# A change to a kernel

A Trainium2 kernel in raw Bass. Each change is traced through the code before it is run; then its result is given, and at the end why.

## The inputs

From the reference program:

~~~python
kernel_name = 'mk_prb_d1_jaxref_r2_836a6c'
~~~

The reference program's inputs, by name, type and shape:

~~~text
L0_attn_x: float32 [8, 1024, 512]
L0_attn_time_decay: float32 [16, 1]
L0_attn_time_first: float32 [16, 1]
L0_attn_time_mix: float32 [1, 1, 512]
L0_attn_Wk: float32 [512, 512]
L0_attn_Wv: float32 [512, 512]
L0_attn_Wr: float32 [512, 512]
L0_attn_Wo: float32 [512, 512]
L0_ffn_weight: float32 [512, 512]
L0_ffn_ln_gamma: float32 [512]
L0_ffn_ln_beta: float32 [512]
~~~

## The kernel

This version passes the check below. Parts that the changes do not touch are left out, as marked.

~~~python
from contextlib import ExitStack
import math
import concourse.bass as bass
from concourse import mybir
F32 = mybir.dt.float32
F32R = mybir.dt.float32r
ALU = mybir.AluOpType
ACT = mybir.ActivationFunctionType
AX = mybir.AxisListType
P = 128
TILE = 512
LN_EPS = 1e-5
FFN_LN_EPS = 1e-3
FFN_EPS = 1e-5
QB = 128.0
K_CLAMP = 60.0
K_EPS = 1e-16
POOL_CHUNKS, ACT_CHUNKS = (0, 1), (2, 3)
ROUND = 1.5 * 2.0 ** 23
SLOT_KINDS = ["ffn_own0", "ffn_other0", "mix_own1", "ffn_own1", "ffn_other1", "mix_next0"]
SLOTS = [(kind, ch) for kind in SLOT_KINDS for ch in range(4)]
SLOT_KINDS_B = ["ffn_other0", "ffn_own0", "mix_own1", "ffn_other1", "ffn_own1", "mix_next0"]
SLOTS_B = [(kind, ch) for kind in SLOT_KINDS_B for ch in range(4)]
STATS_ORDER = ["other0", "own1", "other1", "next0"]
FFN_AFTER = {4: "other0", 9: "own0", 16: "other1", 21: "own1"}
FFN_TILES = ["other0", "own0", "other1", "own1"]
RING = 4
BANK_USES = {"A": ["attn0", "attn1"],
             "B": ["other0", "attn0", "other1", "attn1"]}
ATTN0_AFTER = 12
def mixed_decay_kernel(nc, x, constants, weights, Wf, out):
    B, T, C = x.shape
    CH = C // P
    Q = TILE // P
    HALF = B // 2
    assert (CH, Q, T // TILE, 2 * HALF) == (4, 4, 2, B)
    CHUNKS = 2 * CH
    GROUPS = 3 * CHUNKS
    x_t = x.rearrange("b (t q p) c -> b t p q c", q=Q, p=P)
    out_t = out.rearrange("b (t q p) c -> b t p q c", q=Q, p=P)
    scratch = nc.dram_tensor("attn_scratch", (HALF, T, C), F32, kind="Internal").ap()
    scratch_t = scratch.rearrange("b (t q p) c -> b t p q c", q=Q, p=P)
    ffn_in = nc.dram_tensor("ffn_input", (B, 2, CH, P, TILE), F32, kind="Internal").ap()
    inv_row = nc.dram_tensor("mix_over_ffn", (HALF, 2, TILE), F32, kind="Internal").ap()
    with ExitStack() as ctx:
        def sb(name, shape, dt=F32, align=32):
            return ctx.enter_context(nc.sbuf_tensor(name, shape, dt, align_bytes=align))
        def sem(name):
            return ctx.enter_context(nc.semaphore(name))
        bnst = sb("bn_stats", [P, Q, 6])
        mv = sb("mean_var", [P, 2, Q, 2])
        st = sb("stat_work", [P, 6, Q])
        own = sb("own_stats", [P, 2, 4, Q])
        names = ["k", "v", "r", "o"]
        WH = {n: sb(f"w{n}_hi", [P, CH, C], F32R) for n in names}
        WL = {n: sb(f"w{n}_lo", [P, CH, C], F32R) for n in names}
        WQ = sb("w_ternary", [P, CH, C], F32R)
        X = [sb(f"x{t}", [P, Q, C]) for t in range(2)]
        XN = sb("normed", [P, Q, C])
        ZA = sb("other", [P, Q, C])
        ZB = sb("parked", [P, Q, C])
        U = sb("evacuated", [P, RING, TILE])
        WS = sb("shifted_part", [P, 2, TILE])
        XH = [sb(f"xm_hi{t}", [P, CH, TILE], F32R) for t in range(2)]
        XL = [sb(f"xm_lo{t}", [P, CH, TILE], F32R) for t in range(2)]
        AH = sb("ffn_hi", [P, CH, TILE], F32R)
        AL = sb("ffn_lo", [P, CH, TILE], F32R)
        KV = sb("k_and_kv", [P, 2, 2, TILE])
        E = sb("gate", [P, 2, TILE])
        RH = sb("rwkv_hi", [P, CH, TILE], F32R)
        RL = sb("rwkv_lo", [P, CH, TILE], F32R)
        BC = sb("mix_over_ffn_row", [P, TILE])
        S = sb("scans", [P, 2, TILE + 1])
        PLAIN = ZB
        ident = sb("ident", [P, P], F32, 64)
        cst = sb("constants", [P, 5 * CH])
        tmx, gam, bet, decay, first = (cst[:, i * CH:(i + 1) * CH] for i in range(5))
# ... lines 78 to 80 left out
        half_neg = sb("minus_half", [P, Q])
        half_pos = sb("half", [P, Q])
        inv = sb("mix_over_ffn_stat", [P, 2, Q])
        gamb = sb("gamma_beta", [P, CH])
        betb = sb("beta_beta", [P, CH])
        oth = sb("other_stats", [P, 4, Q])
        am = sb("absmax", [P, 4 * CH])
# ... lines 88 to 92 left out
        KVR = ctx.enter_context(nc.psum_tensor("kvr", [P, 3, TILE], F32))
        OUT = ctx.enter_context(nc.psum_tensor("out_banks", [P, Q, C], F32))
        TB = ctx.enter_context(nc.psum_tensor("transposed", [P, TILE], F32))
# ... lines 96 to 100 left out
        s_plain = [sem(f"plain_input_stored{ch}") for ch in range(CH)]
        s_inv = [sem(f"row_stored{t}") for t in range(2)]
        s_bc = sem("row_loaded")
        s_mix = sem("mix_input_loaded")
        s_fld = [sem(f"ffn_input_loaded{ch}") for ch in range(CH)]
        s_park = sem("parked_loaded")
        s_parkst = sem("parked_stored")
# ... lines 108 to 110 left out
        pe_t = sem("pe_slots")
# ... lines 112 to 117 left out
        act_xn = sem("act_normed")
# ... lines 119 to 124 left out
        act_u = sem("act_evacuated")
        act_h = sem("act_hi")
        act_c = sem("act_constants")
        dve_c = sem("dve_constants")
        dve_w = sem("dve_w_lo")
        dve_q = sem("dve_quantise")
        dve_min = sem("dve_k_clamped")
# ... lines 132 to 137 left out
        dve_x = sem("dve_mixed_or_clipped")
        dve_lo = sem("dve_lo")
# ... lines 140 to 145 left out
        pool_step = sem("pool_steps")
        pool_inv = sem("pool_row")
        pool_v = sem("pool_mix_input")
        dve_past = sem("dve_past_wait")
        pool_past = sem("pool_past_wait")
        pool_xn = sem("pool_normed")
        pool_za = sem("pool_other_normed")
        pool_sum = sem("pool_weight_sum")
        pool_max = sem("pool_gamma")
        STEPS, MIX_STEPS, OTHER_STEPS = 9, 3, 3
        CREDIT = 1
        BANKS = 4
        def slots_before(b, ph, n):
            return n if ph == "P" else CH + len(SLOTS) * b + n
        def ffn_stores_before(b, n):
            return 2 * b + sum(kind.startswith("ffn_own") for kind, _ in SLOTS[n % RING:n:RING])
        def mixes_before(b, n):
            return 2 * CH * (b - HALF) + sum(kind.startswith("mix") for kind, _ in SLOTS_B[:n])
        def splits_before(b, ph, n):
            if ph == "P":
                return n
            if ph == "A":
                return CH + 2 * CH * b + sum(kind.startswith("mix") for kind, _ in SLOTS[:n])
            return CH + 2 * CH * HALF + len(SLOTS) * (b - HALF) + n
        def is_split(ph, n):
            return ph != "A" or SLOTS[n][0].startswith("mix")
        def slot_of(ph, n):
            return ("mix_next0", n) if ph == "P" else (SLOTS_B if ph == "B" else SLOTS)[n]
        def first_slot(kind, ph="A"):
            return (SLOTS_B if ph == "B" else SLOTS).index((kind, 0))
        def normed_count(b, ph, kind):
            if ph == "A":
                return 4 * b + [k for k in SLOT_KINDS if "other" not in k].index(kind) + 1
            return 4 * HALF + 2 * (b - HALF) + ["mix_own1", "mix_next0"].index(kind) + 1
        def stats_number(b, ph, tile):
            if ph == "A":
                return 4 * b + STATS_ORDER.index(tile) + 1
            return 4 * HALF + 2 * (b - HALF) + ["own1", "next0"].index(tile) + 1
        def stats_place(ph, tile):
            return stats_number(0 if ph == "A" else HALF, ph, tile) % 2
        def steps_before(i, ph):
            return STEPS * i if ph == "A" else STEPS * 4 * HALF + MIX_STEPS * (i - 4 * HALF)
        def bank_use(b, ph, what):
            before = Q * BANK_USES[ph].index(what)
            if ph == "A":
                return 2 * Q * b + before
            return 2 * Q * HALF + 4 * Q * (b - HALF) + before
        def slot_ahead(g, is_last):
            return None if is_last and SLOTS[g][0] == "mix_next0" else g
        def ahead_of_part2(n):
            return n is not None and (n + 1 == len(SLOTS) or "mix" in SLOTS[n][0] or "mix" in SLOTS[n + 1][0])
        def shifted(ph, n):
            if ph == "A":
                return (WS[:, 0, :], WS[:, 1, :], BC[:, :], WS[:, 0, :])[n % CH]
            return E[:, n % 2, :] if ph == "P" and n > 1 else WS[:, n % 2, :]
        first_banks = [TB[:, :]] + [KVR[:, i, :] for i in range(3)]
        def slot_bank(ph, n):
            if ph == "P":
                return first_banks[n]
            return OUT[:, Q - 1, :] if (n % 2 == 0) == (n > ATTN0_AFTER) else TB[:, :]
        RAW = {"k": ZB[:, :, :], "v": X[1][:, :, :], "r": KV[:, :, :, :].rearrange("p a b n -> p (a b) n"),
# ... lines 207 to 209 left out
        def _(sp):
            def load_weight(n):
                i = names.index(n)
                sp.dma_start(RAW[n], weights[i].rearrange("(i p) c -> p i c", p=P)).then_inc(s_w[i], 16)
# ... lines 214 to 218 left out
            sp.dma_start(ZA[:, :, :], x_t[HALF, 0]).then_inc(s_oth, 16)
            sp.wait_ge(dve_w, CH)
            load_weight("o")
            sp.wait_ge(dve_w, 2 * CH)
            sp.dma_start(X[1][:, :, :], x_t[0, 1]).then_inc(s_x[1], 16)
            def store_ffn_input(b, n):
                kind, ch = SLOTS[n]
                bb = b + HALF if "other" in kind else b
                sp.wait_ge(act_u, slots_before(b, "A", n) + 1)
                if "other" in kind:
                    sp.dma_start(ffn_in[bb, int(kind[-1]), ch], PLAIN[:, ch, :]).then_inc(s_plain[ch], 16)
                else:
                    sp.dma_start(ffn_in[bb, int(kind[-1]), ch], U[:, n % RING, :]).then_inc(s_fst[n % RING], 16)
            def store_row(b, t):
                sp.wait_ge(pool_inv, 2 * b + t + 1)
                sp.dma_start(inv_row[b, t].rearrange("(q p) -> p q", p=P), inv[:, t, :],
                             allow_slow_non_contiguous=True).then_inc(s_inv[t], 16)
            def load_mix_input(b, t):
                sp.dma_start(XN[:, :, :], ffn_in[b, t].rearrange("c p n -> p c n")).then_inc(s_mix, 16)
                sp.dma_start(BC[:, :], inv_row[b - HALF, t].rearrange("(o n) -> o n", o=1)
                             .to_broadcast([P, TILE])).then_inc(s_bc, 16)
            def batch_a(b, is_last=False):
                for n in range(7):
                    store_ffn_input(b, n)
                sp.wait_ge(pe_t, slots_before(b, "A", first_slot("ffn_other0") + CH))
                sp.dma_start(ZA[:, :, :], x_t[b + HALF, 1]).then_inc(s_oth, 16)
                store_ffn_input(b, 7)
                store_row(b, 0)
                store_ffn_input(b, 12)
                sp.wait_ge(dve_out, BANKS + bank_use(b, "A", "attn0") + Q)
                sp.dma_start(scratch_t[b, 0], X[0][:, :, :]).then_inc(s_xst[0], 16)
                store_ffn_input(b, 13)
                sp.wait_ge(s_xst[0], 16 * b + 16)
                sp.dma_start(X[0][:, :, :], x_t[b + 1, 0]).then_inc(s_x[0], 16)
                for n in range(14, 19):
                    store_ffn_input(b, n)
                if not is_last:
                    sp.wait_ge(pe_t, slots_before(b, "A", first_slot("ffn_other1") + CH))
                    sp.dma_start(ZA[:, :, :], x_t[b + HALF + 1, 0]).then_inc(s_oth, 16)
                store_ffn_input(b, 19)
                store_row(b, 1)
                if is_last:
                    for r in range(RING):
                        sp.wait_ge(s_fst[r], 16 * 2 * HALF)
                        sp.wait_ge(s_plain[r], 16 * 2 * HALF)
                    sp.dma_start(ZB[:, :, :], Wf.rearrange("(i p) c -> p i c", p=P)).then_inc(s_w[4], 16)
                    for t in range(2):
                        sp.wait_ge(s_inv[t], 16 * HALF + 16)
                    sp.wait_ge(pe_t, slots_before(b, "A", first_slot("ffn_other1") + CH))
                    for ch in range(CH):
                        sp.dma_start(ZA[:, ch, :], ffn_in[0, 0, ch]).then_inc(s_fld[ch], 16)
                    sp.wait_ge(pe_t, slots_before(b, "A", len(SLOTS)))
                    sp.wait_ge(dve_x, splits_before(b, "A", len(SLOTS)) - 1)
                    load_mix_input(HALF, 1)
                sp.wait_ge(dve_out, BANKS + bank_use(b, "A", "attn1") + Q)
                sp.dma_start(scratch_t[b, 1], X[1][:, :, :]).then_inc(s_xst[1], 16)
                if is_last:
                    for ch in range(CH):
                        load_ffn_input(HALF, "own0", ch)
                        if ch == 0:
                            load_parked()
                sp.wait_ge(s_xst[1], 16 * b + 16)
                sp.dma_start(X[1][:, :, :], x_t[b + 1, 1]).then_inc(s_x[1], 16)
# ... lines 282 to 339 left out
        def _(pe):
# ... lines 341 to 343 left out
            def transpose_slot(b, ph, n, src):
# ... lines 345 to 349 left out
                last.then_inc(pe_t, 1)
            pe.wait_ge(pool_id, 2)
            for normed in (pool_xn, act_xn):
                pe.wait_ge(normed, CREDIT)
            for m in range(CH):
                transpose_slot(0, "P", m, XN)
            pe.wait_ge(dve_w, CH)
            pe.wait_ge(dve_x, 2)
            def slot(b, ph, n):
                kind, ch = slot_of(ph, n)
                pe.wait_ge(act_u, slots_before(b, ph, n) - (n not in (0, ATTN0_AFTER + 1)))
                if n == 1:
                    pe.wait_ge(dve_out, BANKS + bank_use(b, ph, "attn0"))
                if n == ATTN0_AFTER + 2:
                    pe.wait_ge(dve_out, BANKS + bank_use(b, ph, "attn1"))
                if n % CH == 0:
                    if "other" in kind:
                        for normed in (pool_za, act_za):
                            pe.wait_ge(normed, 2 * b + int(kind[-1]) + 1)
                    else:
                        for normed in (pool_xn, act_xn):
# ... lines 371 to 410 left out
                own_tile = what.startswith("own")
                first_bank = bank_use(b, "B", f"attn{what[-1]}" if own_tile else what)
# ... lines 413 to 427 left out
            def batch(b, ph, is_last=False, is_first=False):
                for g in range(GROUPS):
                    n = slot_ahead(g, is_last)
                    if ph == "B":
                        n = None
                    late = g == ATTN0_AFTER or (is_first and g < 2 * CH)
                    if late and n is not None:
                        project(b, ph, g)
                        slot(b, ph, n)
                    else:
                        if n is not None:
                            slot(b, ph, n)
                        project(b, ph, g)
                    if ph == "B" and g in FFN_AFTER:
                        ffn_out(b, FFN_AFTER[g])
                    if g == ATTN0_AFTER:
                        attn_out(b, ph, 0)
                attn_out(b, ph, 1)
# ... lines 446 to 452 left out
        def _(act):
            nc.scalar.preload_act_table_set("natural_log_exp_and_others")
            act.sem_inc(act_k, CREDIT)
            act.sem_inc(act_r, CREDIT)
            def evacuate(b, ph, n):
                kind, ch = slot_of(ph, n)
                bank = slot_bank(ph, n)
                m = slots_before(b, ph, n)
                mix = kind.startswith("mix")
                if ph != "B":
                    act.wait_ge(pe_t, m + 1)
                act.wait_ge(dve_lo, m + 1)
                if mix and ph != "P":
                    act.wait_ge(dve_x, splits_before(b, ph, n) - (1 if ph == "B" else 2 if n % CH else 0))
                r = n % RING
                if ph == "A":
                    act.wait_ge(s_fst[r], 16 * ffn_stores_before(b, n))
                if mix and ph == "B":
                    act.wait_ge(pool_v, mixes_before(b, n) + 1)
                    nc.scalar.activation(WS[:, n % 2, :], U[:, r, :], ACT.Copy,
                                         scale=tmx1[:, ch:ch + 1]).then_inc(act_u, 1)
                elif mix:
                    if ph != "P":
                        nc.scalar.activation(U[:, r, :], bank, ACT.Copy, scale=tmx[:, ch:ch + 1])
                    nc.scalar.activation(shifted(ph, n), bank, ACT.Copy,
                                         scale=tmx1[:, ch:ch + 1]).then_inc(act_u, 1)
                elif ph == "A":
                    if "other" in kind:
                        act.wait_ge(dve_w, 4 * CH)
                        act.wait_ge(s_plain[ch], 16 * (2 * b + int(kind[-1])))
                        nc.scalar.activation(PLAIN[:, ch, :], bank, ACT.Copy)
                    nc.scalar.activation(U[:, r, :], bank, ACT.Identity, bias=bet[:, ch:ch + 1],
                                         scale=gam[:, ch:ch + 1]).then_inc(act_u, 1)
                else:
                    act.wait_ge(s_fld[ch], 16 * (CH * (b - HALF) + FFN_TILES.index(kind[4:]) + 1))
                    if "other" in kind:
                        nc.scalar.activation(U[:, r, :], ZA[:, ch, :], ACT.Copy,
                                             scale=sc[:, 2:3]).then_inc(act_u, 1)
                    else:
                        nc.scalar.activation(U[:, r, :], ZA[:, ch, :], ACT.Identity, bias=betb[:, ch:ch + 1],
                                             scale=gamb[:, ch:ch + 1]).then_inc(act_u, 1)
            def high_part(b, ph, n):
                kind, ch = slot_of(ph, n)
                if not is_split(ph, n):
                    return
                act.wait_ge(dve_x, splits_before(b, ph, n) + 1)
                if kind.startswith("mix"):
                    t = int(kind[-1])
                    if kind == "mix_own1":
                        act.wait_ge(pe_g, CREDIT + GROUPS * b)
                    elif ph != "P":
                        act.wait_ge(pe_g, CREDIT + GROUPS * b + GROUPS // 2)
                    dst = XH[t][:, ch, :]
                else:
                    t = kind[-1]
                    if kind.startswith("ffn_own") and ch == CH - 1:
                        act.wait_ge(pe_out, bank_use(b, ph, f"other{t}") + Q)
                    else:
                        before = {"ffn_other0": 0, "ffn_own0": CH, "ffn_other1": 2 * CH - 1,
                                  "ffn_own1": 3 * CH - 1}[kind]
                        act.wait_ge(pe_ah, (4 * CH - 2) * (b - HALF) + before + ch + 1)
                    dst = AH[:, ch, :]
                nc.scalar.activation(dst, U[:, n % RING, :], ACT.Copy).then_inc(act_h, 1)
            def normalise(b, ph, kind):
                t = int(kind[-1])
                if "other" in kind:
                    tile, dst, src, stats = f"other{t}", ZA, ZA, oth
                else:
                    tile, dst, src, stats = ("own1" if t else "next0"), XN, X[t], own[:, t]
                ffn = kind.startswith("ffn")
                i = 4 * b if kind == "ffn_own0" else stats_number(b, ph, tile)
                act.wait_ge(pool_step, STEPS + steps_before(i, ph) + (OTHER_STEPS if "other" in kind else STEPS if ffn else MIX_STEPS))
                for q in ACT_CHUNKS:
                    last = nc.scalar.activation(dst[:, q, :], src[:, q, :], ACT.Identity,
                                                bias=stats[:, 2 * ffn + 1, q:q + 1],
                                                scale=stats[:, 2 * ffn, q:q + 1])
                last.then_inc(act_za if "other" in kind else act_xn, 1)
            NORMALISE_AT = {2: "ffn_other0", 6: "mix_own1", 14: "ffn_other1", 18: "mix_next0"}
            def weight_hi(n):
                act.wait_ge(s_w[names.index(n)], 16)
                for ch in range(CH):
                    nc.scalar.activation(WH[n][:, ch, :], RAW[n][:, ch, :], ACT.Copy).then_inc(hi_w[n], 1)
# ... lines 535 to 547 left out
                evacuate(0, "P", m)
            for m in range(CH):
                high_part(0, "P", m)
            act.wait_ge(pool_step, STEPS + STEPS)
            for q in ACT_CHUNKS:
                last = nc.scalar.activation(XN[:, q, :], X[0][:, q, :], ACT.Identity,
                                            bias=own[:, 0, 3, q:q + 1], scale=own[:, 0, 2, q:q + 1])
            last.then_inc(act_xn, 1)
            weight_hi("r")
            act.wait_ge(dve_w, 3 * CH)
            def exp_k(b, c):
                act.wait_ge(pe_g, CREDIT + GROUPS * b + 3 * c + 1)
                act.wait_ge(dve_rl, CHUNKS * b + c + 1)
                nc.scalar.activation(KV[:, c % 2, 0, :], KVR[:, 0, :], ACT.Exp).then_inc(act_k, 1)
            def exp_r(b, c):
                act.wait_ge(pe_g, CREDIT + GROUPS * b + 3 * c + 3)
                nc.scalar.activation(E[:, c % 2, :], KVR[:, 2, :], ACT.Exp, scale=-1.0).then_inc(act_r, 1)
                act.wait_ge(act_r, CREDIT + CHUNKS * b + c + 1)
                nc.scalar.activation(E[:, c % 2, :], E[:, c % 2, :], ACT.Ln, bias=one_c[:, :]).then_inc(act_le, 1)
# ... lines 567 to 585 left out
            def batch(b, ph, is_last=False, last_a=False):
                last = None
                for g in range(GROUPS):
                    c, m = divmod(g, 3)
                    n = slot_ahead(g, is_last)
                    part1_first = ahead_of_part2(n)
                    if part1_first:
                        evacuate(b, ph, n)
                    hurry = ph == "A" and g == GROUPS - 1
                    wait_one = ph == "A" and g == ATTN0_AFTER - 3
                    if ph == "A" and g == ATTN0_AFTER - 2:
                        high_part(b, ph, last - 1)
                    if last is not None and not hurry and not wait_one:
                        high_part(b, ph, last)
                    if n is not None and not part1_first:
                        evacuate(b, ph, n)
                    last = n
                    if ph == "A" and g in NORMALISE_AT:
                        normalise(b, ph, NORMALISE_AT[g])
                    if m == 0:
                        exp_k(b, c)
                        if c:
                            ln_sums(b, c - 1)
                            if c == CH:
                                quotient(b, c - 1)
                                rwkv_hi(b, ph, c - 1)
                    elif m == 1 and c and c != CH:
                        quotient(b, c - 1)
                    elif m == 2:
                        if c and c != CH and not hurry:
                            rwkv_hi(b, ph, c - 1)
                        if g == ATTN0_AFTER - 1:
                            high_part(b, ph, last)
                            last = None
                            if ph == "A":
                                normalise(b, ph, "ffn_own1")
                        exp_r(b, c)
                ln_sums(b, CHUNKS - 1)
                if ph == "A":
                    rwkv_hi(b, ph, CHUNKS - 2)
                elif last is not None:
                    high_part(b, ph, last)
                quotient(b, CHUNKS - 1)
                rwkv_hi(b, ph, CHUNKS - 1)
                if ph == "A":
                    for n in (len(SLOTS) - 2, len(SLOTS) - 1):
                        high_part(b, ph, n)
                if last_a:
                    act.wait_ge(dve_q, 3)
                    for i in range(CH):
                        nc.scalar.activation(WQ[:, i, :], ZB[:, i, :], ACT.Sign,
                                             bias=round_c[:, :]).then_inc(act_q, 1)
                elif ph == "A":
                    normalise(b + 1, ph, "ffn_own0")
            with act.Fori(0, HALF - 1) as b:
                batch(b, "A")
            batch(HALF - 1, "A", last_a=True)
# ... lines 643 to 647 left out
        def _(dve):
            V = nc.vector
# ... lines 650 to 678 left out
                if tile == "next0":
# ... lines 680 to 683 left out
                elif tile == "own1":
# ... lines 685 to 802 left out
            def add_out(b, ph, what, banks=None):
                use = bank_use(b, ph, what)
                t = int(what[-1])
                if what.startswith("attn"):
                    tile = X[t]
                    for normed in (pool_xn, act_xn):
                        dve.wait_ge(normed, CREDIT + (4 * HALF if ph == "B" else normed_count(b, ph, f"ffn_own{t}")))
                    if ph == "B":
                        dve.wait_ge(s_x[t], 16 * (b + t))
                else:
# ... lines 813 to 817 left out
            STATS_AT = {4: "own1", 16: "next0"}
            ADDS_AT = {5: [("other0", [0])], 6: [("other0", [1])], 7: [("other0", [2, 3])],
# ... lines 820 to 913 left out
            tile_stats(0, "A", "other0", False)
# ... lines 915 to 922 left out
        def _(pool):
            G = nc.gpsimd
            pool.sem_inc(pool_step, STEPS)
            for t in range(2):
                pool.sem_inc(s_inv[t], 16)
            G.memset(ident[:, :], 0.0).then_inc(pool_id, 1)
            pool.wait_ge(pool_id, 1)
            G.affine_select(out=ident[:, :], in_=ident[:, :], compare_op=ALU.not_equal, fill=1.0, base=0,
                            pattern=[[-1, P]], channel_multiplier=1).then_inc(pool_id, 1)
            def step(i, ph, k, instruction):
                instruction.then_inc(pool_step, 1)
                pool.wait_ge(pool_step, STEPS + steps_before(i, ph) + k)
                pool.sem_inc(pool_past, 1)
            def mix_scale(i, ph, r, dst):
                mean, var = mv[:, r, :, 0], mv[:, r, :, 1]
                pool.wait_ge(dve_mv, i + 1)
                pool.sem_inc(pool_past, 1)
                G.tensor_scalar(st[:, 5, :], mean, -1.0, 0.0, ALU.mult, ALU.add)
                step(i, ph, 1, G.tensor_scalar(st[:, 0, :], var, 1.0, LN_EPS, ALU.mult, ALU.add))
                step(i, ph, 2, G.tensor_tensor(dst[:, 0, :], st[:, 0, :], half_neg[:, :], ALU.pow))
                step(i, ph, 3, G.tensor_tensor(dst[:, 1, :], st[:, 5, :], dst[:, 0, :], ALU.mult))
            def ffn_scale(i, r, dst):
                var = mv[:, r, :, 1]
                step(i, "A", 4, G.tensor_tensor(st[:, 1, :], var, dst[:, 0, :], ALU.mult))
                step(i, "A", 5, G.tensor_tensor(st[:, 2, :], st[:, 1, :], dst[:, 0, :], ALU.mult))
                step(i, "A", 6, G.tensor_scalar(st[:, 3, :], st[:, 2, :], 1.0, FFN_LN_EPS, ALU.mult, ALU.add))
                step(i, "A", 7, G.tensor_tensor(st[:, 4, :], st[:, 3, :], half_neg[:, :], ALU.pow))
                step(i, "A", 8, G.tensor_tensor(dst[:, 2, :], st[:, 4, :], dst[:, 0, :], ALU.mult))
                step(i, "A", STEPS, G.tensor_tensor(dst[:, 3, :], st[:, 5, :], dst[:, 2, :], ALU.mult))
            def normalise(dst, src, stats, ffn, done, chunks=POOL_CHUNKS):
                pool.sem_inc(pool_past, 1)
                for q in chunks:
                    last = G.tensor_scalar(dst[:, q, :], src[:, q, :], stats[:, 2 * ffn, q:q + 1],
                                           stats[:, 2 * ffn + 1, q:q + 1], ALU.mult, ALU.add)
                last.then_inc(done, 1)
            pool.wait_ge(dve_c, 1)
            mix_scale(0, "A", 0, own[:, 0])
            normalise(XN, X[0], own[:, 0], 0, pool_xn)
            ffn_scale(0, 0, own[:, 0])
            pool.wait_ge(pe_t, CH)
            normalise(XN, X[0], own[:, 0], 1, pool_xn)
            pool.wait_ge(s_w[1], 16)
            for ch in range(CH):
                G.tensor_copy(WH["v"][:, ch, :], RAW["v"][:, ch, :]).then_inc(hi_w["v"], 1)
            pool.wait_ge(s_w[3], 16)
            for ch in range(CH):
                G.tensor_copy(WH["o"][:, ch, :], RAW["o"][:, ch, :]).then_inc(hi_w["o"], 1)
            def call(b, tile):
                return stats_number(b, "A", tile), stats_place("A", tile)
            def mix_call(b, ph, tile):
                return stats_number(b, ph, tile), ph, stats_place(ph, tile)
            def other(b, tile):
                i, r = call(b, tile)
                t = int(tile[-1])
                mean, var = mv[:, r, :, 0], mv[:, r, :, 1]
                pool.wait_ge(dve_mv, i + 1)
                pool.sem_inc(pool_past, 1)
                G.tensor_scalar(st[:, 5, :], mean, -1.0, 0.0, ALU.mult, ALU.add)
                step(i, "A", 1, G.tensor_scalar(st[:, 0, :], var, 1.0 + FFN_LN_EPS, LN_EPS * FFN_LN_EPS, ALU.mult,
                                                ALU.add))
                step(i, "A", 2, G.tensor_tensor(oth[:, 2, :], st[:, 0, :], half_neg[:, :], ALU.pow))
                step(i, "A", OTHER_STEPS, G.tensor_tensor(oth[:, 3, :], st[:, 5, :], oth[:, 2, :], ALU.mult))
                normalise(ZA, ZA, oth, 1, pool_za)
                step(i, "A", 4, G.tensor_scalar(st[:, 1, :], var, 1.0, LN_EPS, ALU.mult, ALU.add))
                step(i, "A", 5, G.tensor_tensor(st[:, 2, :], st[:, 1, :], half_neg[:, :], ALU.pow))
                step(i, "A", 6, G.tensor_tensor(st[:, 3, :], st[:, 0, :], half_pos[:, :], ALU.pow))
                pool.wait_ge(s_inv[t], 16 * b + 16)
                G.tensor_tensor(inv[:, t, :], st[:, 3, :], st[:, 2, :], ALU.mult).then_inc(pool_inv, 1)
                pool.sem_inc(pool_step, STEPS - 6)
            def batch_a(b, is_last=False):
                mix_scale(*mix_call(b, "A", "own1"), own[:, 1])
                pool.wait_ge(pe_t, slots_before(b, "A", first_slot("ffn_own0") + CH))
                normalise(XN, X[1], own[:, 1], 0, pool_xn)
                ffn_scale(*call(b, "own1"), own[:, 1])
                pool.wait_ge(pe_t, slots_before(b, "A", first_slot("mix_own1") + CH))
                normalise(XN, X[1], own[:, 1], 1, pool_xn)
                other(b, "other1")
                mix_scale(*mix_call(b, "A", "next0"), own[:, 0])
                pool.wait_ge(pe_t, slots_before(b, "A", first_slot("ffn_own1") + CH))
                normalise(XN, X[0], own[:, 0], 0, pool_xn)
                if not is_last:
                    ffn_scale(*call(b, "next0"), own[:, 0])
                    pool.wait_ge(pe_t, slots_before(b, "A", len(SLOTS)))
                    normalise(XN, X[0], own[:, 0], 1, pool_xn)
                    other(b + 1, "other0")
            def mix_input(b, n):
                kind, ch = SLOTS_B[n]
                tile = 2 * (b - HALF) + (kind == "mix_next0") + 1
                if ch == 0:
                    pool.wait_ge(s_mix, 16 * tile)
                    pool.wait_ge(s_bc, 16 * tile)
                pool.wait_ge(dve_lo, slots_before(b, "B", n) + 1)
                G.tensor_tensor(U[:, n % RING, :], XN[:, ch, :], BC[:, :], ALU.mult).then_inc(pool_v, 1)
# ... lines 1016 to 1030 left out
_X, _WEIGHTS, _FFN = "L0_attn_x", ["L0_attn_Wk", "L0_attn_Wv", "L0_attn_Wr", "L0_attn_Wo"], "L0_ffn_weight"
def kernel(**inputs):
# ... lines 1033 to 1037 left out
    C = x.shape[2]
# ... lines 1039 to 1047 left out
    args = [nc.dram_tensor(n, a.shape, mybir.dt.from_np(a.dtype), kind="ExternalInput").ap()
            for n, a in arrays.items()]
    result = nc.dram_tensor("out", x.shape, F32, kind="ExternalOutput").ap()
# ... lines 1051 to 1054 left out
~~~

## The check

Each version is built for the chip and then run in the instruction-level simulator with its race detector on. The run must end, and the outputs must be finite and agree with the reference within bounds. A version can fail by a data race, a semaphore race, a deadlock, NaN or inf, wrong values, a read of memory that it has not written, or a refusal by the build. The simulator fills memory that was never written with NaN and refuses most reads of bytes that still belong to an earlier tile. The race detector takes semaphore waits and drains, with what follows from them, as order. Queue order serves between TensorE's matmuls and transposes, except in the row-tile case below; on another engine it does not order a compute instruction's write after an earlier compute instruction's read, whatever the distance. It also counts as data races, when nothing orders them, two engines on one PSUM bank and 32-partition quadrant, reads included; two matmuls from different row tiles of one tiling mode into one bank and quadrant; and two Pool instructions in which different Q7 cores both read or both write the same 16 partitions, the cores being counted from each operand's start partition. A wait on an engine's compute instruction covers its earlier compute instructions. Most reads of SBUF or PSUM bytes last written under another tensor's name are refused, padding included.

## Change 1, to the kernel above

~~~diff
--- before.py
+++ after.py
@@ -25,6 +25,7 @@
 FFN_AFTER = {4: "other0", 9: "own0", 16: "other1", 21: "own1"}
 FFN_TILES = ["other0", "own0", "other1", "own1"]
 RING = 4
+FFN_ROOM = 176640
 BANK_USES = {"A": ["attn0", "attn1"],
              "B": ["other0", "attn0", "other1", "attn1"]}
 ATTN0_AFTER = 12
@@ -42,6 +43,7 @@
     scratch_t = scratch.rearrange("b (t q p) c -> b t p q c", q=Q, p=P)
     ffn_in = nc.dram_tensor("ffn_input", (B, 2, CH, P, TILE), F32, kind="Internal").ap()
     inv_row = nc.dram_tensor("mix_over_ffn", (HALF, 2, TILE), F32, kind="Internal").ap()
+    ratio_row = nc.dram_tensor("ffn_over_mix", (HALF, 2, TILE), F32, kind="Internal").ap()
     with ExitStack() as ctx:
         def sb(name, shape, dt=F32, align=32):
             return ctx.enter_context(nc.sbuf_tensor(name, shape, dt, align_bytes=align))
@@ -65,6 +67,8 @@
         XL = [sb(f"xm_lo{t}", [P, CH, TILE], F32R) for t in range(2)]
         AH = sb("ffn_hi", [P, CH, TILE], F32R)
         AL = sb("ffn_lo", [P, CH, TILE], F32R)
+        Y = nc.alloc_sbuf_tensor_at("own_normed", [P, CH, TILE], F32, offset=FFN_ROOM)
+        RROW = nc.alloc_sbuf_tensor_at("ffn_over_mix_rows", [P, 2, TILE], F32, offset=FFN_ROOM + 4 * CH * TILE)
         KV = sb("k_and_kv", [P, 2, 2, TILE])
         E = sb("gate", [P, 2, TILE])
         RH = sb("rwkv_hi", [P, CH, TILE], F32R)
@@ -81,6 +85,7 @@
         half_neg = sb("minus_half", [P, Q])
         half_pos = sb("half", [P, Q])
         inv = sb("mix_over_ffn_stat", [P, 2, Q])
+        ratio = sb("ffn_over_mix_stat", [P, 2, Q])
         gamb = sb("gamma_beta", [P, CH])
         betb = sb("beta_beta", [P, CH])
         oth = sb("other_stats", [P, 4, Q])
@@ -101,6 +106,8 @@
         s_plain = [sem(f"plain_input_stored{ch}") for ch in range(CH)]
         s_inv = [sem(f"row_stored{t}") for t in range(2)]
         s_bc = sem("row_loaded")
+        s_ratio = [sem(f"ratio_row_stored{t}") for t in range(2)]
+        s_rrow = [sem(f"ratio_row_loaded{t}") for t in range(2)]
         s_mix = sem("mix_input_loaded")
         s_fld = [sem(f"ffn_input_loaded{ch}") for ch in range(CH)]
         s_park = sem("parked_loaded")
@@ -125,6 +132,7 @@
         act_u = sem("act_evacuated")
         act_h = sem("act_hi")
         act_c = sem("act_constants")
+        act_first = sem("act_first_own_copied")
         dve_c = sem("dve_constants")
         dve_w = sem("dve_w_lo")
         dve_q = sem("dve_quantise")
@@ -146,17 +154,28 @@
         pool_step = sem("pool_steps")
         pool_inv = sem("pool_row")
         pool_v = sem("pool_mix_input")
+        pool_ratio = sem("pool_ratio_row")
+        pool_z = sem("pool_own_ffn_input")
         dve_past = sem("dve_past_wait")
         pool_past = sem("pool_past_wait")
         pool_xn = sem("pool_normed")
         pool_za = sem("pool_other_normed")
         pool_sum = sem("pool_weight_sum")
         pool_max = sem("pool_gamma")
-        STEPS, MIX_STEPS, OTHER_STEPS = 9, 3, 3
+        STEPS, MIX_STEPS, OTHER_STEPS = 7, 3, 3
         CREDIT = 1
         BANKS = 4
         def slots_before(b, ph, n):
             return n if ph == "P" else CH + len(SLOTS) * b + n
+        def is_virtual(n):
+            return SLOTS[n][0].startswith("ffn_own")
+        def pe_slots_before(b, ph, n):
+            if ph == "P":
+                return n
+            per_batch = sum(not is_virtual(k) for k in range(len(SLOTS)))
+            return CH + per_batch * b + sum(not is_virtual(k) for k in range(n))
+        def virtual_before(b, n):
+            return 2 * CH * b + sum(is_virtual(k) for k in range(n))
         def ffn_stores_before(b, n):
             return 2 * b + sum(kind.startswith("ffn_own") for kind, _ in SLOTS[n % RING:n:RING])
         def mixes_before(b, n):
@@ -175,8 +194,8 @@
             return (SLOTS_B if ph == "B" else SLOTS).index((kind, 0))
         def normed_count(b, ph, kind):
             if ph == "A":
-                return 4 * b + [k for k in SLOT_KINDS if "other" not in k].index(kind) + 1
-            return 4 * HALF + 2 * (b - HALF) + ["mix_own1", "mix_next0"].index(kind) + 1
+                return 2 * b + ["mix_own1", "mix_next0"].index(kind) + 1
+            return 2 * HALF
         def stats_number(b, ph, tile):
             if ph == "A":
                 return 4 * b + STATS_ORDER.index(tile) + 1
@@ -198,7 +217,7 @@
             if ph == "A":
                 return (WS[:, 0, :], WS[:, 1, :], BC[:, :], WS[:, 0, :])[n % CH]
             return E[:, n % 2, :] if ph == "P" and n > 1 else WS[:, n % 2, :]
-        first_banks = [TB[:, :]] + [KVR[:, i, :] for i in range(3)]
+        first_banks = [OUT[:, q, :] for q in range(Q)]
         def slot_bank(ph, n):
             if ph == "P":
                 return first_banks[n]
@@ -219,8 +238,14 @@
             sp.dma_start(ZA[:, :, :], x_t[HALF, 0]).then_inc(s_oth, 16)
             sp.wait_ge(dve_w, CH)
             load_weight("o")
+            sp.wait_ge(pool_ratio, 1)
+            sp.dma_start(ratio_row[0, 0].rearrange("(q p) -> p q", p=P), ratio[:, 0, :],
+                         allow_slow_non_contiguous=True).then_inc(s_ratio[0], 16)
             sp.wait_ge(dve_w, 2 * CH)
             sp.dma_start(X[1][:, :, :], x_t[0, 1]).then_inc(s_x[1], 16)
+            sp.wait_ge(s_ratio[0], 16)
+            sp.dma_start(RROW[:, 0, :], ratio_row[0, 0].rearrange("(o n) -> o n", o=1)
+                         .to_broadcast([P, TILE])).then_inc(s_rrow[0], 16)
             def store_ffn_input(b, n):
                 kind, ch = SLOTS[n]
                 bb = b + HALF if "other" in kind else b
@@ -233,6 +258,15 @@
                 sp.wait_ge(pool_inv, 2 * b + t + 1)
                 sp.dma_start(inv_row[b, t].rearrange("(q p) -> p q", p=P), inv[:, t, :],
                              allow_slow_non_contiguous=True).then_inc(s_inv[t], 16)
+            def store_ratio(b, t):
+                sp.wait_ge(pool_ratio, 2 * b + t + 1)
+                sp.dma_start(ratio_row[b, t].rearrange("(q p) -> p q", p=P), ratio[:, t, :],
+                             allow_slow_non_contiguous=True).then_inc(s_ratio[t], 16)
+            def load_ratio(b, t, reader_done):
+                sp.wait_ge(s_ratio[t], 16 * b + 16)
+                sp.wait_ge(pool_z, reader_done)
+                sp.dma_start(RROW[:, t, :], ratio_row[b, t].rearrange("(o n) -> o n", o=1)
+                             .to_broadcast([P, TILE])).then_inc(s_rrow[t], 16)
             def load_mix_input(b, t):
                 sp.dma_start(XN[:, :, :], ffn_in[b, t].rearrange("c p n -> p c n")).then_inc(s_mix, 16)
                 sp.dma_start(BC[:, :], inv_row[b - HALF, t].rearrange("(o n) -> o n", o=1)
@@ -240,23 +274,30 @@
             def batch_a(b, is_last=False):
                 for n in range(7):
                     store_ffn_input(b, n)
-                sp.wait_ge(pe_t, slots_before(b, "A", first_slot("ffn_other0") + CH))
+                sp.wait_ge(pe_t, pe_slots_before(b, "A", first_slot("ffn_other0") + CH))
                 sp.dma_start(ZA[:, :, :], x_t[b + HALF, 1]).then_inc(s_oth, 16)
                 store_ffn_input(b, 7)
                 store_row(b, 0)
+                store_ratio(b, 1)
+                load_ratio(b, 1, virtual_before(b, CH))
                 store_ffn_input(b, 12)
                 sp.wait_ge(dve_out, BANKS + bank_use(b, "A", "attn0") + Q)
                 sp.dma_start(scratch_t[b, 0], X[0][:, :, :]).then_inc(s_xst[0], 16)
                 store_ffn_input(b, 13)
                 sp.wait_ge(s_xst[0], 16 * b + 16)
                 sp.dma_start(X[0][:, :, :], x_t[b + 1, 0]).then_inc(s_x[0], 16)
-                for n in range(14, 19):
+                for n in range(14, 18):
                     store_ffn_input(b, n)
                 if not is_last:
-                    sp.wait_ge(pe_t, slots_before(b, "A", first_slot("ffn_other1") + CH))
+                    store_ratio(b + 1, 0)
+                store_ffn_input(b, 18)
+                if not is_last:
+                    sp.wait_ge(pe_t, pe_slots_before(b, "A", first_slot("ffn_other1") + CH))
                     sp.dma_start(ZA[:, :, :], x_t[b + HALF + 1, 0]).then_inc(s_oth, 16)
                 store_ffn_input(b, 19)
                 store_row(b, 1)
+                if not is_last:
+                    load_ratio(b + 1, 0, virtual_before(b, len(SLOTS)))
                 if is_last:
                     for r in range(RING):
                         sp.wait_ge(s_fst[r], 16 * 2 * HALF)
@@ -264,10 +305,10 @@
                     sp.dma_start(ZB[:, :, :], Wf.rearrange("(i p) c -> p i c", p=P)).then_inc(s_w[4], 16)
                     for t in range(2):
                         sp.wait_ge(s_inv[t], 16 * HALF + 16)
-                    sp.wait_ge(pe_t, slots_before(b, "A", first_slot("ffn_other1") + CH))
+                    sp.wait_ge(pe_t, pe_slots_before(b, "A", first_slot("ffn_other1") + CH))
                     for ch in range(CH):
                         sp.dma_start(ZA[:, ch, :], ffn_in[0, 0, ch]).then_inc(s_fld[ch], 16)
-                    sp.wait_ge(pe_t, slots_before(b, "A", len(SLOTS)))
+                    sp.wait_ge(pe_t, pe_slots_before(b, "A", len(SLOTS)))
                     sp.wait_ge(dve_x, splits_before(b, "A", len(SLOTS)) - 1)
                     load_mix_input(HALF, 1)
                 sp.wait_ge(dve_out, BANKS + bank_use(b, "A", "attn1") + Q)
@@ -354,13 +395,12 @@
             for m in range(CH):
                 transpose_slot(0, "P", m, XN)
             pe.wait_ge(dve_w, CH)
-            pe.wait_ge(dve_x, 2)
             def slot(b, ph, n):
                 kind, ch = slot_of(ph, n)
-                pe.wait_ge(act_u, slots_before(b, ph, n) - (n not in (0, ATTN0_AFTER + 1)))
-                if n == 1:
+                pe.wait_ge(act_u, slots_before(b, ph, {4: 0, 5: 0, 16: 12, 17: 12}.get(n, n - 1)))
+                if n == 5:
                     pe.wait_ge(dve_out, BANKS + bank_use(b, ph, "attn0"))
-                if n == ATTN0_AFTER + 2:
+                if n == 16:
                     pe.wait_ge(dve_out, BANKS + bank_use(b, ph, "attn1"))
                 if n % CH == 0:
                     if "other" in kind:
@@ -428,7 +468,7 @@
             def batch(b, ph, is_last=False, is_first=False):
                 for g in range(GROUPS):
                     n = slot_ahead(g, is_last)
-                    if ph == "B":
+                    if ph == "B" or n is not None and is_virtual(n):
                         n = None
                     late = g == ATTN0_AFTER or (is_first and g < 2 * CH)
                     if late and n is not None:
@@ -454,13 +494,16 @@
             nc.scalar.preload_act_table_set("natural_log_exp_and_others")
             act.sem_inc(act_k, CREDIT)
             act.sem_inc(act_r, CREDIT)
-            def evacuate(b, ph, n):
+            def evacuate(b, ph, n, copy_own=True):
                 kind, ch = slot_of(ph, n)
                 bank = slot_bank(ph, n)
                 m = slots_before(b, ph, n)
                 mix = kind.startswith("mix")
-                if ph != "B":
-                    act.wait_ge(pe_t, m + 1)
+                virtual = ph == "A" and is_virtual(n)
+                if virtual:
+                    act.wait_ge(pool_z, virtual_before(b, n) + 1)
+                elif ph != "B":
+                    act.wait_ge(pe_t, pe_slots_before(b, ph, n) + 1)
                 act.wait_ge(dve_lo, m + 1)
                 if mix and ph != "P":
                     act.wait_ge(dve_x, splits_before(b, ph, n) - (1 if ph == "B" else 2 if n % CH else 0))
@@ -473,6 +516,8 @@
                                          scale=tmx1[:, ch:ch + 1]).then_inc(act_u, 1)
                 elif mix:
                     if ph != "P":
+                        if copy_own:
+                            nc.scalar.activation(Y[:, ch, :], bank, ACT.Copy)
                         nc.scalar.activation(U[:, r, :], bank, ACT.Copy, scale=tmx[:, ch:ch + 1])
                     nc.scalar.activation(shifted(ph, n), bank, ACT.Copy,
                                          scale=tmx1[:, ch:ch + 1]).then_inc(act_u, 1)
@@ -481,7 +526,8 @@
                         act.wait_ge(dve_w, 4 * CH)
                         act.wait_ge(s_plain[ch], 16 * (2 * b + int(kind[-1])))
                         nc.scalar.activation(PLAIN[:, ch, :], bank, ACT.Copy)
-                    nc.scalar.activation(U[:, r, :], bank, ACT.Identity, bias=bet[:, ch:ch + 1],
+                    nc.scalar.activation(U[:, r, :], U[:, r, :] if virtual else bank, ACT.Identity,
+                                         bias=bet[:, ch:ch + 1],
                                          scale=gam[:, ch:ch + 1]).then_inc(act_u, 1)
                 else:
                     act.wait_ge(s_fld[ch], 16 * (CH * (b - HALF) + FFN_TILES.index(kind[4:]) + 1))
@@ -520,8 +566,8 @@
                 else:
                     tile, dst, src, stats = ("own1" if t else "next0"), XN, X[t], own[:, t]
                 ffn = kind.startswith("ffn")
-                i = 4 * b if kind == "ffn_own0" else stats_number(b, ph, tile)
-                act.wait_ge(pool_step, STEPS + steps_before(i, ph) + (OTHER_STEPS if "other" in kind else STEPS if ffn else MIX_STEPS))
+                i = stats_number(b, ph, tile)
+                act.wait_ge(pool_step, STEPS + steps_before(i, ph) + (OTHER_STEPS if "other" in kind else MIX_STEPS))
                 for q in ACT_CHUNKS:
                     last = nc.scalar.activation(dst[:, q, :], src[:, q, :], ACT.Identity,
                                                 bias=stats[:, 2 * ffn + 1, q:q + 1],
@@ -548,12 +594,10 @@
                 evacuate(0, "P", m)
             for m in range(CH):
                 high_part(0, "P", m)
-            act.wait_ge(pool_step, STEPS + STEPS)
-            for q in ACT_CHUNKS:
-                last = nc.scalar.activation(XN[:, q, :], X[0][:, q, :], ACT.Identity,
-                                            bias=own[:, 0, 3, q:q + 1], scale=own[:, 0, 2, q:q + 1])
-            last.then_inc(act_xn, 1)
             weight_hi("r")
+            for ch in range(CH):
+                last = nc.scalar.activation(Y[:, ch, :], first_banks[ch], ACT.Copy)
+            last.then_inc(act_first, 1)
             act.wait_ge(dve_w, 3 * CH)
             def exp_k(b, c):
                 act.wait_ge(pe_g, CREDIT + GROUPS * b + 3 * c + 1)
@@ -589,8 +633,9 @@
                     c, m = divmod(g, 3)
                     n = slot_ahead(g, is_last)
                     part1_first = ahead_of_part2(n)
+                    keep = not (last_a and n is not None and SLOTS[n][0] == "mix_next0")
                     if part1_first:
-                        evacuate(b, ph, n)
+                        evacuate(b, ph, n, keep)
                     hurry = ph == "A" and g == GROUPS - 1
                     wait_one = ph == "A" and g == ATTN0_AFTER - 3
                     if ph == "A" and g == ATTN0_AFTER - 2:
@@ -598,7 +643,7 @@
                     if last is not None and not hurry and not wait_one:
                         high_part(b, ph, last)
                     if n is not None and not part1_first:
-                        evacuate(b, ph, n)
+                        evacuate(b, ph, n, keep)
                     last = n
                     if ph == "A" and g in NORMALISE_AT:
                         normalise(b, ph, NORMALISE_AT[g])
@@ -617,8 +662,6 @@
                         if g == ATTN0_AFTER - 1:
                             high_part(b, ph, last)
                             last = None
-                            if ph == "A":
-                                normalise(b, ph, "ffn_own1")
                         exp_r(b, c)
                 ln_sums(b, CHUNKS - 1)
                 if ph == "A":
@@ -635,8 +678,6 @@
                     for i in range(CH):
                         nc.scalar.activation(WQ[:, i, :], ZB[:, i, :], ACT.Sign,
                                              bias=round_c[:, :]).then_inc(act_q, 1)
-                elif ph == "A":
-                    normalise(b + 1, ph, "ffn_own0")
             with act.Fori(0, HALF - 1) as b:
                 batch(b, "A")
             batch(HALF - 1, "A", last_a=True)
@@ -806,7 +847,7 @@
                 if what.startswith("attn"):
                     tile = X[t]
                     for normed in (pool_xn, act_xn):
-                        dve.wait_ge(normed, CREDIT + (4 * HALF if ph == "B" else normed_count(b, ph, f"ffn_own{t}")))
+                        dve.wait_ge(normed, CREDIT + (2 * HALF if ph == "B" else 2 * b + t))
                     if ph == "B":
                         dve.wait_ge(s_x[t], 16 * (b + t))
                 else:
@@ -925,6 +966,7 @@
             pool.sem_inc(pool_step, STEPS)
             for t in range(2):
                 pool.sem_inc(s_inv[t], 16)
+                pool.sem_inc(s_ratio[t], 16)
             G.memset(ident[:, :], 0.0).then_inc(pool_id, 1)
             pool.wait_ge(pool_id, 1)
             G.affine_select(out=ident[:, :], in_=ident[:, :], compare_op=ALU.not_equal, fill=1.0, base=0,
@@ -941,14 +983,15 @@
                 step(i, ph, 1, G.tensor_scalar(st[:, 0, :], var, 1.0, LN_EPS, ALU.mult, ALU.add))
                 step(i, ph, 2, G.tensor_tensor(dst[:, 0, :], st[:, 0, :], half_neg[:, :], ALU.pow))
                 step(i, ph, 3, G.tensor_tensor(dst[:, 1, :], st[:, 5, :], dst[:, 0, :], ALU.mult))
-            def ffn_scale(i, r, dst):
+            def ffn_scale(i, r, dst, b, t):
                 var = mv[:, r, :, 1]
                 step(i, "A", 4, G.tensor_tensor(st[:, 1, :], var, dst[:, 0, :], ALU.mult))
                 step(i, "A", 5, G.tensor_tensor(st[:, 2, :], st[:, 1, :], dst[:, 0, :], ALU.mult))
                 step(i, "A", 6, G.tensor_scalar(st[:, 3, :], st[:, 2, :], 1.0, FFN_LN_EPS, ALU.mult, ALU.add))
-                step(i, "A", 7, G.tensor_tensor(st[:, 4, :], st[:, 3, :], half_neg[:, :], ALU.pow))
-                step(i, "A", 8, G.tensor_tensor(dst[:, 2, :], st[:, 4, :], dst[:, 0, :], ALU.mult))
-                step(i, "A", STEPS, G.tensor_tensor(dst[:, 3, :], st[:, 5, :], dst[:, 2, :], ALU.mult))
+                pool.wait_ge(s_ratio[t], 16 * b + 16)
+                pool.sem_inc(pool_past, 1)
+                step(i, "A", STEPS, G.tensor_tensor(ratio[:, t, :], st[:, 3, :], half_neg[:, :], ALU.pow))
+                pool.sem_inc(pool_ratio, 1)
             def normalise(dst, src, stats, ffn, done, chunks=POOL_CHUNKS):
                 pool.sem_inc(pool_past, 1)
                 for q in chunks:
@@ -958,9 +1001,7 @@
             pool.wait_ge(dve_c, 1)
             mix_scale(0, "A", 0, own[:, 0])
             normalise(XN, X[0], own[:, 0], 0, pool_xn)
-            ffn_scale(0, 0, own[:, 0])
-            pool.wait_ge(pe_t, CH)
-            normalise(XN, X[0], own[:, 0], 1, pool_xn)
+            ffn_scale(0, 0, own[:, 0], 0, 0)
             pool.wait_ge(s_w[1], 16)
             for ch in range(CH):
                 G.tensor_copy(WH["v"][:, ch, :], RAW["v"][:, ch, :]).then_inc(hi_w["v"], 1)
@@ -990,21 +1031,34 @@
                 G.tensor_tensor(inv[:, t, :], st[:, 3, :], st[:, 2, :], ALU.mult).then_inc(pool_inv, 1)
                 pool.sem_inc(pool_step, STEPS - 6)
             def batch_a(b, is_last=False):
+                for ch in range(CH):
+                    own_ffn_input(b, first_slot("ffn_own0") + ch)
                 mix_scale(*mix_call(b, "A", "own1"), own[:, 1])
-                pool.wait_ge(pe_t, slots_before(b, "A", first_slot("ffn_own0") + CH))
+                pool.wait_ge(pe_t, pe_slots_before(b, "A", 0))
                 normalise(XN, X[1], own[:, 1], 0, pool_xn)
-                ffn_scale(*call(b, "own1"), own[:, 1])
-                pool.wait_ge(pe_t, slots_before(b, "A", first_slot("mix_own1") + CH))
-                normalise(XN, X[1], own[:, 1], 1, pool_xn)
+                ffn_scale(*call(b, "own1"), own[:, 1], b, 1)
+                for ch in range(2):
+                    own_ffn_input(b, first_slot("ffn_own1") + ch)
                 other(b, "other1")
+                for ch in range(2, CH):
+                    own_ffn_input(b, first_slot("ffn_own1") + ch)
                 mix_scale(*mix_call(b, "A", "next0"), own[:, 0])
-                pool.wait_ge(pe_t, slots_before(b, "A", first_slot("ffn_own1") + CH))
+                pool.wait_ge(pe_t, pe_slots_before(b, "A", first_slot("ffn_own1")))
                 normalise(XN, X[0], own[:, 0], 0, pool_xn)
                 if not is_last:
-                    ffn_scale(*call(b, "next0"), own[:, 0])
-                    pool.wait_ge(pe_t, slots_before(b, "A", len(SLOTS)))
-                    normalise(XN, X[0], own[:, 0], 1, pool_xn)
+                    ffn_scale(*call(b, "next0"), own[:, 0], b + 1, 0)
                     other(b + 1, "other0")
+            def own_ffn_input(b, n):
+                kind, ch = SLOTS[n]
+                t = int(kind[-1])
+                pool.wait_ge(s_rrow[t], 16 * b + 16)
+                pool.wait_ge(dve_lo, slots_before(b, "A", n) + 1)
+                if t:
+                    pool.wait_ge(act_u, slots_before(b, "A", first_slot("mix_own1") + ch) + 1)
+                else:
+                    pool.wait_ge(act_first, 1)
+                    pool.wait_ge(act_u, slots_before(b, "A", first_slot("mix_next0") + ch - len(SLOTS)) + 1)
+                G.tensor_tensor(U[:, n % RING, :], Y[:, ch, :], RROW[:, t, :], ALU.mult).then_inc(pool_z, 1)
             def mix_input(b, n):
                 kind, ch = SLOTS_B[n]
                 tile = 2 * (b - HALF) + (kind == "mix_next0") + 1
~~~

### Trace

1. Hunks in order.
- `FFN_ROOM`, `ratio_row`: a fixed SBUF offset, and a DRAM tensor (HALF, 2, 512).
- `Y` (8192 B per partition), `RROW` (4096 B) at fixed offsets; `ratio` (32 B).
- Semaphores `s_ratio[2]`, `s_rrow[2]`, `act_first`, `pool_ratio`, `pool_z`; `STEPS` 9 to 7.
- `is_virtual`, `pe_slots_before`, `virtual_before`; `normed_count` changed.
- `first_banks` becomes the four `OUT` banks.
- SP: ratio stores and row loads, before and inside the loop.
- PE: own-FFN slots skipped, waits renumbered.
- ACT: `Y` copies, virtual evacuation from `U`, own FFN normalises removed.
- DVE: `add_out` normed thresholds.
- Pool: credits on `s_ratio`, shorter `ffn_scale`, `own_ffn_input`.

2. Placement. The named tensors before `AH` add up to 96+64+96+128 = 384, four hi and four lo weights 65536, `WQ` 8192, `X` 16384, `XN`, `ZA`, `ZB`, `U` 32768, `WS` 4096, `XH` and `XL` 32768. The total is 160128. With 16384 B below and 128 B more, `AH` would start at 176640, exactly `FFN_ROOM`; `Y` then covers `AH`, and `RROW` the first half of `AL`. With a base of only 128 B it would cover `KV` and `E` instead. The allocator's base is not printed, so this stays open. The name points to `AH`/`AL`, which the printed splits write only in phase B. `Y` and `RROW` are then written under their own names before their reads, by ACT and by DMA.

3. Step counts. `ffn_scale` now issues steps 4, 5, 6 and `STEPS` = 7, and `mix_scale` gives 3, so 7 in all. `other` gives 6 plus `pool.sem_inc(pool_step, STEPS - 6)` = 1, so 7. The last batch's `next0` gives 3, and `steps_before(4*HALF+1, "B")` is 28·HALF + 3. The counts agree.

4. PE counts. Slots 0-3 and 12-15 are virtual, so 16 real slots per batch. For b=0, `pe_slots_before` of slot 4 is 4, of slot 8 is 8, of slot 16 is 12, of slot 24 is 20. Pool's wait before `next0` asks for `pe_slots_before(0, "A", 12)` = 12, which is after `mix_own1`'s four transposes have read `XN`. The reuse of `XN` is ordered.

5. `OUT` as first banks. Could PE slot 5 write `OUT[:, 3]` while ACT still copies it into `Y`? Its `act_u` wait reaches only the P evacuations, and `Y` is copied after those. Slot 4, however, waits `act_za` ≥ 1, which ACT raises in `normalise` at g=2, later in its own stream than the `Y` copies. A wait on an engine's compute instruction covers its earlier compute instructions, so the bank is free. `own_ffn_input` waits `act_first` ≥ 1 before reading `Y`.

6. Ratio semaphores. Pool begins with `pool.sem_inc(s_ratio[t], 16)`, a credit of 16. `ffn_scale` waits `s_ratio[t]` ≥ 16·b+16 before writing `ratio[:, t, :]`. For b=0 that is the credit alone; for b=1 it is the credit plus store 0. As a guard for reusing `ratio` this is right: stores 0 to b-1 have read it.

7. Does the load of the row use the same count? At the start SP waits `pool_ratio` ≥ 1 and starts the store from `ratio[:, 0, :]` to `ratio_row[0, 0]` with `then_inc(s_ratio[0], 16)`. It then waits `dve_w` ≥ 8, loads `X[1]`, runs `sp.wait_ge(s_ratio[0], 16)` and starts the `RROW[:, 0, :]` load from `ratio_row[0, 0]`. The credit has already brought `s_ratio[0]` to 16; the store brings it to 32. The credit precedes `pool_ratio` in Pool's stream, so on every schedule the wait at 16 is already met when the store is issued. It does not show that the store landed.

8. Could another line order the two DMAs? `dve_w` ≥ 8 comes from the weight split, which in the printed lines depends on the weight loads and `hi_w`, not on this store. Pool's next wait that needs store 0 of t=0 is `ffn_scale(..., b + 1, 0)` at 32, much later. Both DMAs are on SP's queue, but the Trainium skill's DMA page says that a DMA reading what an earlier one wrote may see stale data even on the same queue; only the full completion count orders them. The DRAM write and DRAM read of `ratio_row[0, 0]` are therefore unordered.

9. Loop trips. For b=0, `store_ratio(0, 1)` takes `s_ratio[1]` from 16 to 32, and `load_ratio(0, 1, 4)` waits 16·0+16 = 16. Its `pool_z` ≥ 4 means that slots 0-3 were multiplied, not that the store finished. For b=1 the store takes it from 32 to 48 and the wait asks 32, one store short. For t=0, `store_ratio(1, 0)` takes `s_ratio[0]` from 32 to 48 and `load_ratio(1, 0, 8)` waits 32. The last batch has the same gap for t=1. The existing rows differ: `s_inv[t]` is awaited at 16·HALF+16, credit plus all stores, before the phase B loads.

10. Could it be a semaphore race instead? The credit is fixed before each store, so the threshold is met by a definite earlier increment. The fault is ordering of memory. Stale or unwritten row bytes would be a consequence that depends on timing; the 1 MiB `X[1]` load and the wait on `dve_w` make the store likely to land first in the first case.

11. Remaining places. Pool's `own_ffn_input` takes its two inputs and output all in SBUF, legal for Pool. Slots 0-3 need `s_rrow[0]` ≥ 16 for b=0, the single prologue load; b=1 needs 32, from `load_ratio(1, 0, ...)`. Slots 12-13 need `s_rrow[1]` ≥ 16, whose load waits only for slots 0-3 on Pool, which come earlier. No cycle of waits appears. `Y` is rewritten by ACT at slots 8-11 after ACT waited `pool_z` for slots 0-3, and at 20-23 after 12-15, so its reuse is closed.

12. Forecast. The open placement in step 2 is a possible fault. The missing store-to-load order on `ratio_row` holds on every schedule and is met first in the prologue, at `sp.wait_ge(s_ratio[0], 16)`. The race detector should report a DRAM data race there.

Verdict before the run: it fails with a data race (chance of passing: 4 in 100).

### Result

The version failed with a data race.

~~~text
RaceCondition: Single-core race (core 0)
READ(ffn_over_mix) without proper synchronization with prior op WRITE(ffn_over_mix) that updates ratio_row_stored0 to 32, but this READ only waited on ratio_row_stored0 >= 16. Both are SDMA packets (numbered per (queue, engine) ring, over the whole run, in the order their producers registered them): prior is packets on HWDGE queue of SP (qSPDynamicHW) engines 0,1,2,3,4,5,6,7,8,9,10,11,12,13,14,15 (#10 on engine 0); current is packets on HWDGE queue of SP (qSPDynamicHW) engines 0,1,2,3,4,5,6,7,8,9,10,11,12,13,14,15 (#12 on engine 0): the two DMAs spray these bytes over their engines differently [cut]
Prior Instruction I-66 :  SP DMACopy wait:S[pool_ratio_row]>=1 out=[dt.float32@ffn_over_mix_set:[[1, 128], [128, 4], [1, 1]]] in=[dt.float32@ffn_over_mix_stat_set:[[8, 128], [1, 4], [1, 1]]] queue=qSPDynamicHW mode=Copy oob_is_err=True cce_op=AluOpType.bypass single_packet=False ant_dge_precooked=True  update:S[ratio_row_stored0]+=16
Current Instruction I-70 :  SP DMACopy wait:S[ratio_row_stored0]>=16 out=[dt.float32@ffn_over_mix_rows_50_set:[[1024, 128], [1, 512]]] in=[dt.float32@ffn_over_mix_set:[[0, 128], [1, 512]]] queue=qSPDynamicHW mode=Copy oob_is_err=True cce_op=AluOpType.bypass single_packet=False ant_dge_precooked=True  update:S[ratio_row_loaded0]+=16
~~~

## Trying a fix

Steps 7 and 9 found it: I-66's store takes ratio_row_stored0 (`s_ratio[0]`) to 32, while I-70's load waits only for >= 16, the credit. Both the prologue wait and `load_ratio` need one store more, 32 and 16·b+32; Pool's `ffn_scale` guard stays.

~~~diff
--- before.py
+++ after.py
@@ -244,5 +244,5 @@
             sp.wait_ge(dve_w, 2 * CH)
             sp.dma_start(X[1][:, :, :], x_t[0, 1]).then_inc(s_x[1], 16)
-            sp.wait_ge(s_ratio[0], 16)
+            sp.wait_ge(s_ratio[0], 32)
             sp.dma_start(RROW[:, 0, :], ratio_row[0, 0].rearrange("(o n) -> o n", o=1)
                          .to_broadcast([P, TILE])).then_inc(s_rrow[0], 16)
@@ -264,5 +264,5 @@
                              allow_slow_non_contiguous=True).then_inc(s_ratio[t], 16)
             def load_ratio(b, t, reader_done):
-                sp.wait_ge(s_ratio[t], 16 * b + 16)
+                sp.wait_ge(s_ratio[t], 16 * b + 32)
                 sp.wait_ge(pool_z, reader_done)
                 sp.dma_start(RROW[:, t, :], ratio_row[b, t].rearrange("(o n) -> o n", o=1)
~~~

Credit 16 plus stores 0 to b gives 16·b+32, so each load now follows its own row's full completion. Every such store is issued earlier by SP, so no wait becomes unreachable. The next store on that semaphore comes after the wait, so no new semaphore race appears. The placement at `FFN_ROOM` and left-out waits, such as those on `dve_lo` and the split order, could still hide a second fault, yet the printed counts agree. Chance of passing: 84 in 100.

The patched version passed the check.

The run confirms that the two new thresholds pass the check; the patched version was not run on a chip. The patch cures the fault, since the count then includes the store that each load reads. All parts of the change stay. SP issues nothing behind either wait before that store has landed. Neither hunk was tested alone. The forecast's remark on `dve_lo` and the split order rests partly on left-out lines.

## Why change 1 failed

The deciding rule is the Trainium skill's DMA page: a DMA that reads what an earlier one wrote needs the earlier one's full completion count, and one queue does not order them. Before the change these rows and their two DMAs did not exist; the similar `inv_row` loads were protected by a wait for the credit and all stores. A chip could read stale rows (not run).

The trace in hindsight. The forecast was right. Steps 6 and 7 decided it, separating the credit's proper use for `ratio` from its misuse for the load; step 9 carried it through the loop.

Step 11 is false in "whose load waits only for slots 0-3 on Pool". `load_ratio` also waits on `s_ratio[t]`, and SP reaches it behind `store_ratio(b, 1)`, which needs `pool_ratio` ≥ 2b + 2 from Pool (2 for b=0). That increment precedes slot 12 in Pool's stream, so this wait closes no cycle.

Step 8's "in the printed lines depends on the weight loads and `hi_w`" is unsupported, since the DVE lines that raise `dve_w` are left out, and step 10's "likely to land first" is a guess (not run). The patched version settles, for the check, that the placement left open in step 2 does no harm, and it bears out step 11's "No cycle of waits appears".

To carry over. Where a semaphore starts with a credit so that a writer may pass its first reuse wait, recount separately the threshold for a DMA that reads the stored data: it needs the credit plus every store up to and including its own, unless another wait already orders the load after that store.
